# A change to a kernel

A Trainium2 kernel in raw Bass. Each change is traced through the code before it is run; then its result is given, and at the end why.

## The kernel

This version passes the check below. Parts that the changes do not touch are left out, as marked.

~~~python
from contextlib import ExitStack
import numpy as np
import concourse.bass as bass
from concourse import mybir
F32 = mybir.dt.float32
BF16 = mybir.dt.bfloat16
I32 = mybir.dt.int32
U8 = mybir.dt.uint8
ALU = mybir.AluOpType
ACT = mybir.ActivationFunctionType
AXX = mybir.AxisListType.X
B, T, D = 16, 64, 256
J, CD = 1601, 192
P = 128
TILES = B * T // P
NJ = (J + P - 1) // P
JL = J - (NJ - 1) * P
# ... lines 18 to 20 left out
XH, XD, KTOP = 4, 32, 32
# ... lines 22 to 66 left out
    c["earlier"] = np.tile((np.arange(8)[None, :] < np.arange(8)[:, None]).reshape(1, 64), (P, 1)).astype(f)
# ... lines 68 to 110 left out
def bank(v, n):
    return v.rearrange("p a b -> p (a b)")[:, 0:n]
class Own:
    def __init__(self, eng, sem):
        self.eng, self.sem, self.n = eng, sem, 0
    def mark(self, ins):
        self.n += 1
        ins.then_inc(self.sem, 1)
        return self.n
    def need(self, n):
        self.eng.wait_ge(self.sem, n)
    def step(self, ins):
        self.need(self.mark(ins))
    def end(self):
        self.need(self.n)
        self.eng.sem_clear(self.sem)
def perceiver(nc, ins, out, stages="ABCDEFG"):
    with ExitStack() as ctx:
        def sb(name, shape, dt=F32):
            return ctx.enter_context(nc.sbuf_tensor(name, shape, dt))
        S = Events(nc, ctx)
        U = 2
        X = sb("X", [P, TILES, D])
        CX = sb("CX", [P, 2, TILES * P])
        ident = sb("ident", [P, P])
        twice_eye = sb("twice_eye", [P, T])
# ... lines 137 to 142 left out
        earlier = sb("earlier", [P, 8, 8])
        pair_diag = sb("pair_diag", [P, 32])
# ... lines 145 to 157 left out
        def spare():
            carried.append(1)
            return carrier[:, len(carried) - 1:len(carried)]
# ... lines 161 to 164 left out
        PS = ctx.enter_context(nc.psum_tensor("PS", [P, 8, 512], F32))
# ... lines 166 to 175 left out
        wk1 = R1b.take(2, D)
        wv1 = R1b.take(2, D)
        wo1 = R1b.take(2, D)
# ... lines 179 to 228 left out
        xn = both(lambda: ar.take(D))
        xnT = both(lambda: ar.take(2, P))
# ... lines 231 to 272 left out
        ectx = [ar.take(2, J) for _ in range(2)]
        ehi = ar.take((3 * J + 1) // 2).bitcast(BF16)[:, 0:3 * J].rearrange("p (a b) -> p a b", a=3)
        cx16 = CX[:].rearrange("p a b -> p (a b)").bitcast(BF16)
        elo = [cx16[:, 0:J], cx16[:, J + 1:2 * J + 1],
# ... lines 277 to 279 left out
        eV = ar.take(NJ, 8, 33)
        eP = [ar.take(2 * 512) for _ in range(2)]
# ... lines 282 to 290 left out
        eo = ar.take(8, 32)
        eoT = ar.take(2, P)
        erz = ar.take(8)
        def flat(v):
            return v.rearrange("p a b -> p (a b)")
        def v_ln(dve, v, own, j, name, src, dst, ready=None):
# ... lines 297 to 374 left out
        def act_B(act, cp):
            act.wait_ge(S["A_done"], 4)
            with act.Fori(0, TILES // U) as j:
                for u in range(U):
                    act.wait_ge(S["B_ctT_psum"], j * U + u + 1)
                    cp(flat(ctT[u]), PS[:, 4 * u, 0:D]).then_inc(S["B_ctT"], 1)
                for u in range(U):
                    act.wait_ge(S["B_h_tp"], j * U + u + 1)
                    cp(flat(xnT[u]), PS[:, 4 * u + 1, 0:D]).then_inc(S["B_hT"], 1)
# ... lines 384 to 441 left out
        def pe_C(pe, mm, mm2):
            pe.wait_ge(S["wC_in"], 16 * 7)
            with pe.Fori(0, TILES // U) as j:
                n = lambda u: j * U + u + 1
                for u in range(U):
                    pe.wait_ge(S["C_end"], j * U)
                    pe.wait_ge(S["C_xn"], n(u))
                    pe_turn(pe, u, 0, xn[u]).then_inc(S["C_tp"], 1)
                for u in range(U):
                    pe.wait_ge(S["C_xnT"], n(u))
                    xs = [xnT[u][:, c, :] for c in range(2)]
                    mm2(PS[:, 4 * u + 1, 0:P], [adown[:, c, :] for c in range(2)], xs).then_inc(S["C_lat_psum"], 1)
# ... lines 454 to 478 left out
                for u in range(U):
                    pe.wait_ge(S["C_pr"], n(u))
                    for i in range(8):
                        i_ = pe.transpose(PS[:, 4 * u + i // 4, (i % 4) * P:(i % 4 + 1) * P],
                                          flat(pr[u])[:, i * P:(i + 1) * P], ident[:])
                    i_.then_inc(S["C_pr_tp"], 1)
                for u in range(U):
                    pe.wait_ge(S["C_prT"], n(u))
                    for i in range(8):
                        for b in range(2):
                            bs = slice(b * T, (b + 1) * T)
# ... lines 490 to 492 left out
                for u in range(U):
                    pe.wait_ge(S["C_oc"], n(u))
                    pe_turn(pe, u, 3, flat(oc[u])).then_inc(S["C_oc_tp"], 1)
                for u in range(U):
                    pe.wait_ge(S["C_ocT"], n(u))
                    mm2(PS[:, 4 * u, 0:D], [ocT[u][:, c, :] for c in range(2)], [ao[:, c, :] for c in range(2)]
                        ).then_inc(S["C_y_psum"], 1)
        def act_C(act, cp):
            act.wait_ge(S["C_vz0"], 1)
            with act.Fori(0, TILES // U) as j:
                n = lambda u: j * U + u + 1
                for u in range(U):
                    act.wait_ge(S["C_tp"], n(u))
                    cp(flat(xnT[u]), PS[:, 4 * u, 0:D]).then_inc(S["C_xnT"], 1)
                for u in range(U):
                    act.wait_ge(S["C_lat_psum"], n(u))
                    cp(latT[u], PS[:, 4 * u + 1, 0:P])
                    cp(lat2[u], PS[:, 4 * u + 1, 0:P].rearrange("p (b i) -> p b i", b=2).unsqueeze(2).to_broadcast([P, 2, 2, T])
                       ).then_inc(S["C_latT"], 1)
                for u in range(U):
                    act.wait_ge(S["C_qkv_psum"], n(u))
                    for h in range(2):
                        hs = slice(h * T, (h + 1) * T)
# ... lines 516 to 518 left out
                for u in range(U):
                    act.wait_ge(S["C_rot_tp"], n(u))
                    cp(flat(kTs[u]), PS[:, 4 * u + 1, 0:D]).then_inc(S["C_kT"], 1)
                for u in range(U):
                    act.wait_ge(S["C_sub"], n(u))
                    nc.scalar.activation(flat(pr[u]), flat(pr[u]), ACT.Exp).then_inc(S["C_pr"], 1)
                for u in range(U):
                    act.wait_ge(S["C_pr_tp"], n(u))
                    cp(flat(prT[u]), bank(PS[:, 4 * u:4 * u + 2, :], 8 * P)).then_inc(S["C_prT"], 1)
                for u in range(U):
                    act.wait_ge(S["C_oc_tp"], n(u))
                    cp(flat(ocT[u]), PS[:, 4 * u + 3, 0:D]).then_inc(S["C_ocT"], 1)
        def dve_C(dve, v):
# ... lines 532 to 535 left out
            with dve.Fori(0, TILES // U) as j:
                n = lambda u: j * U + u + 1
                own = Own(dve, S["dve_turn"])
                m = v_ln(dve, v, own, j, "C0", lambda u: xtile(j, u), lambda u: xn[u])
# ... lines 540 to 552 left out
                for u in range(U):
                    dve.wait_ge(S["C_rot_tp"], n(u))
                    for c in range(2):
                        i_ = v.tensor_tensor(qz[u][:, c], PS[:, 4 * u, c * P:(c + 1) * P].unsqueeze(1).to_broadcast([P, 8, P]),
                                             head_of_row[:].unsqueeze(2).to_broadcast([P, 8, P]), ALU.mult)
                    i_.then_inc(S["C_qz"], 1)
                for u in range(U):
                    dve.wait_ge(S["C_s_psum"], n(u))
                    s_ = bank(PS[:, 4 * u + 2:4 * u + 4, :], H16 * T).rearrange("p (a b) -> p a b", a=H16)
                    own.step(v.tensor_reduce(st[u][:, 0, :], s_, AXX, ALU.max))
                    v.tensor_tensor(pr[u], s_, st[u][:, 0, :].unsqueeze(2).to_broadcast([P, H16, T]), ALU.subtract
                                    ).then_inc(S["C_sub"], 1)
                for u in range(U):
                    dve.wait_ge(S["C_pr"], n(u))
                    own.step(v.tensor_reduce(st[u][:, 1, :], pr[u], AXX, ALU.add))
                    m[u] = own.mark(v.reciprocal(st[u][:, 2, :], st[u][:, 1, :]))
                for u in range(U):
                    own.need(m[u])
                    dve.wait_ge(S["C_o_psum"], n(u))
                    v.tensor_tensor(oc[u], PS[:, 4 * u + 2, 0:D].rearrange("p (a b) -> p a b", a=H16),
                                    st[u][:, 2, :].unsqueeze(2).to_broadcast([P, H16, 16]), ALU.mult).then_inc(S["C_oc"], 1)
                for u in range(U):
                    dve.wait_ge(S["C_y_psum"], n(u))
                    nc.vector.memset(spare(), 0.0)
                    v.tensor_tensor(xtile(j, u), xtile(j, u), PS[:, 4 * u, 0:D], ALU.add).then_inc(S["C_end"], 1)
                own.end()
                dve.wait_ge(S["C_end"], n(U - 1))
                v.memset(spare(), 0.0)
        def pe_D(pe, mm, mm2):
            pe.wait_ge(S["wD_in"], WD)
            with pe.Fori(0, TILES // U) as j:
                n = lambda u: j * U + u + 1
                for u in range(U):
                    pe.wait_ge(S["D_end"], j * U)
                    pe.wait_ge(S["D_xn"], n(u))
                    pe_turn(pe, u, 0, xn[u]).then_inc(S["D_tp"], 1)
                for u in range(U):
                    pe.wait_ge(S["D_xnT"], n(u))
                    mm2(PS[:, 4 * u + 1, 0:NE], [xnT[u][:, c, :] for c in range(2)], [router[:, c, :] for c in range(2)]
                        ).then_inc(S["D_logit_psum"], 1)
                def experts(u, es, turn):
                    for i, e_ in enumerate(es):
                        for w, bk in ((wgate, 2), (wup, 3)):
                            i_ = mm2(PS[:, 4 * u + bk, i * P:(i + 1) * P], [w[:, c, e_, :] for c in range(2)],
                                     [xnT[u][:, c, :] for c in range(2)])
# ... lines 598 to 600 left out
                for u in range(U):
                    pe.wait_ge(S["D_comb"], n(u))
                    pe.transpose(PS[0:NE, 4 * u + 1, 0:P], rt[u][:, 15, :], ident[:]).then_inc(S["D_comb_tp"], 1)
# ... lines 604 to 621 left out
        def act_D(act, cp):
            with act.Fori(0, TILES // U) as j:
                n = lambda u: j * U + u + 1
                for u in range(U):
                    act.wait_ge(S["D_tp"], n(u))
                    cp(flat(xnT[u]), PS[:, 4 * u, 0:D]).then_inc(S["D_xnT"], 1)
# ... lines 628 to 643 left out
        def dve_D(dve, v):
            dve.wait_ge(S["wD_in"], WD)
            with dve.Fori(0, TILES // U) as j:
                n = lambda u: j * U + u + 1
                own = Own(dve, S["dve_turn"])
                m = v_ln(dve, v, own, j, "D0", lambda u: xtile(j, u), lambda u: xn[u])
# ... lines 650 to 652 left out
                def route(u):
# ... lines 654 to 657 left out
                    own.step(v.reciprocal(r(1), r(1)))
                    own.step(tt(r(2), r(1), rbias, ALU.add))
                    pairs = r(2).rearrange("p (a b) -> p a b", b=2)
                    own.mark(tt(r(3, 0, 4).unsqueeze(2), pairs[:, :, 0:1], pairs[:, :, 1:2], ALU.max))
                    own.step(tt(r(4, 0, 4).unsqueeze(2), pairs[:, :, 0:1], pairs[:, :, 1:2], ALU.min))
                    hi = r(3, 0, 4).rearrange("p (a b) -> p a b", b=2)
                    lo = r(4, 0, 4).rearrange("p (a b) -> p a b", b=2)
                    own.mark(tt(r(5, 0, 2).unsqueeze(2), hi[:, :, 0:1], hi[:, :, 1:2], ALU.max))
                    own.mark(tt(r(6, 0, 2).unsqueeze(2), hi[:, :, 0:1], hi[:, :, 1:2], ALU.min))
                    own.step(tt(r(7, 0, 2).unsqueeze(2), lo[:, :, 0:1], lo[:, :, 1:2], ALU.max))
# ... lines 668 to 671 left out
                    own.step(tt(r(9).rearrange("p (a b) -> p a b", b=4), r(2).rearrange("p (a b) -> p a b", b=4),
                                r(8, 0, 2).unsqueeze(2).to_broadcast([P, 2, 4]), ALU.mult))
                    mine = r(9).unsqueeze(2).to_broadcast([P, 8, 8])
                    other = r(9).unsqueeze(1).to_broadcast([P, 8, 8])
# ... lines 676 to 683 left out
                    own.step(v.reciprocal(r(12, 1, 2), r(12, 0, 1)))
                    v.tensor_scalar(r(15), r(11), r(12, 1, 2), None, ALU.mult).then_inc(S["D_comb"], 1)
                def glu(u, w, turn, cb):
                    dve.wait_ge(S["D_th"], j * (3 * U) + turn * U + u + 1)
                    h_ = flat(h9[u])[:, turn * 4 * P:turn * 4 * P + w]
# ... lines 689 to 702 left out
                    glu(u, P, 2, None)
                for u in range(U):
                    dve.wait_ge(S["D_y_psum"], n(u))
                    nc.vector.memset(spare(), 0.0)
                    v.tensor_tensor(xtile(j, u), xtile(j, u), PS[:, 4 * u + 1, 0:D], ALU.add).then_inc(S["D_end"], 1)
                own.end()
                dve.wait_ge(S["D_end"], n(U - 1))
                v.memset(spare(), 0.0)
        SETS = ((0, 6), (6, 6), (12, 4))
        NPAIR = [n // 2 for _, n in SETS]
        def kset(h):
            return h // 6
        def pe_E(pe, mm, mm2):
            pe.wait_ge(S["wE_in"], WE)
            pe.wait_ge(S["E_ready"], 1)
# ... lines 718 to 767 stand in the diff
                        for m, (h0, nh) in enumerate(SETS):
                            i_ = mm2(PS[0:nh * 16, 7, m * P:(m + 1) * P], [wq1[:, c, h0 * 16:(h0 + nh) * 16] for c in range(2)],
                                     [xnT[0][:, c, :] for c in range(2)])
                        i_.then_inc(S["E_q_psum"], 1)
                    values(g, b, 2)
                    values(g, b, 3)
# ... lines 774 to 779 stand in the diff
                        m = kset(2 * p)
                        if n % 2 == 0 and (p == 0 or kset(2 * p - 2) != m):
                            pe.wait_ge(S[f"E_kst{m}"], (g + 1) * 48 * NPAIR[m])
                        if n == 1:
                            pe.wait_ge(S["E_klo"], g * 3 + 4)
                        if n >= 3:
                            pe.wait_ge(S["E_max"], g * 16 + n - 2)
                        for i in range(2):
                            js = slice((n % 2 * 2 + i) * 512, min(J, (n % 2 * 2 + i + 1) * 512))
                            i_ = mm(PS[:, slot + i, 0:js.stop - js.start], flat(eqz[0:97, 2 * p:2 * p + 2, :]), ekst[0:97, p, js],
                                    start=True, stop=True)
                        i_.then_inc(S["E_s_psum"], 1)
                        if n == 0:
                            values(g, b, 4)
                        if n == 7:
                            values(g, b, 5, (0,))
                        if n == 15:
                            values(g, b, 5, (1,))
# ... lines 798 to 801 left out
                    values(g, b, 6)
                    pe.wait_ge(S["E_mrow"], g + 1)
                    pe.wait_ge(S["E_mrow_v"], g + 1)
                    def attend(c):
                        pe.wait_ge(S["E_p"], g * NJ + c + 1)
                        if c == 0:
                            pe.wait_ge(S["E_v"], g * 7 + 8)
                        r = P if c < NJ - 1 else JL
                        for p in range(8):
                            i_ = mm(PS[0:33, 6 + p // 4, (p % 4) * P:(p % 4 + 1) * P], eV[0:r, c, p, :], eP[c % 2][0:r, p * P:(p + 1) * P],
                                    start=c == 0 and p % 4 == 0, stop=c == NJ - 1 and p % 4 == 3, skip_group_check=True)
                        i_.then_inc(S["E_pv"], 1)
                    for c in range(NJ):
                        r = P if c < NJ - 1 else JL
                        if c >= 2:
                            pe.wait_ge(S["E_p"], g * NJ + c - 1)
                        for p in range(8):
                            i_ = mm(PS[0:r, 2 * (c % 2) + p // 4, (p % 4) * P:(p % 4 + 1) * P], ekst[0:KR, p, c * P:c * P + r],
                                    flat(eqz[0:KR, 2 * p:2 * p + 2, :]), start=True, stop=True)
                        i_.then_inc(S["E_sT_psum"], 1)
# ... lines 822 to 858 stand in the diff
                        act.wait_ge(S["E_q_psum"], t + 1)
                        for m, (h0, nh) in enumerate(SETS):
                            i_ = cp(eqhi[0:nh * 16, m, :], PS[0:nh * 16, 7, m * P:(m + 1) * P], 0.25)
                        i_.then_inc(S["E_qhi"], 1)
                    values_out(g, 2)
                    values_out(g, 3)
                    high(g, 2)
                    values_out(g, 4)
                    values_out(g, 5)
                    act.wait_ge(S["E_mrow_psum"], g + 1)
                    cp(flat(eqz[96:KR, 0:8, :]), PS[96:KR, 6, :]).then_inc(S["E_mrow"], 1)
                    values_out(g, 6)
                    for c in range(NJ):
                        r = P if c < NJ - 1 else JL
                        act.wait_ge(S["E_sT_psum"], g * NJ + c + 2)
                        if c >= 2:
                            act.wait_ge(S["E_pv"], g * NJ + c)
                        nc.scalar.activation(eP[c % 2][0:r, :], bank(PS[0:r, 2 * (c % 2):2 * (c % 2) + 2, :], 1024), ACT.Exp
# ... lines 877 to 883 stand in the diff
            own.step(v.memset(ekst[96:KR, :, :], 1.0))
            own.step(v.memset(eqz[:, :, :], 1.0))
            own.step(v.memset(emax[:, :, 0:96], 0.0))
            own.step(v.memset(emax[:, :, 96:97], 1.0))
            own.step(v.tensor_copy(ident16, ident[:]))
            own.step(v.tensor_reduce(ehalf_of_row, head_of_row[:].rearrange("p (a b) -> p b a", b=2), AXX, ALU.add))
# ... lines 890 to 896 stand in the diff
                own.step(v.bn_aggr(b_[:, 6:8], b_[:, 0:6]))
                v.tensor_scalar(b_[:, 8:9], b_[:, 7:8], EPS, None, ALU.add).then_inc(S["E0_var"], 1)
# ... lines 899 to 911 stand in the diff
                        for m, (h0, nh) in enumerate(SETS):
                            rs = slice(0, nh * 16)
                            i_ = v.scalar_tensor_tensor(eqlo[rs, m, :], PS[rs, 7, m * P:(m + 1) * P], 0.25, eqhi[rs, m, :],
                                                        ALU.mult, ALU.subtract)
                        i_.then_inc(S["E_qlo"], 1)
                    if b == 0:
                        dve.wait_ge(S["E_qst"], t * 144 + 144)
                    v.memset(spare(), 0.0)
                    q_ = eqst[0:96, :, b * T:(b + 1) * T]
                    z_ = eqz[0:96, :, :].rearrange("p (a h) i -> p a h i", h=2)
                    for h in range(2):
                        i_ = v.scalar_tensor_tensor(z_[:, :, h, :], q_, valid[0:96, bass.ds(t * 2 + b, 1)],
                                                    ehalf_of_row[0:96, h:h + 1].unsqueeze(2).to_broadcast([96, 8, T]),
                                                    ALU.mult, ALU.mult)
                    i_.then_inc(S["E_qz"], 1)
                    low(g, 2)
                    for n in range(16):
                        slot = (6, 0, 2)[n % 3]
                        dve.wait_ge(S["E_s_psum"], g * 16 + n + 1)
                        v.tensor_reduce(ehalf[:, n // 2, n % 2:n % 2 + 1], bank(PS[:, slot:slot + 2, :], (1024, J - 1024)[n % 2]),
                                        AXX, ALU.max, negate=True).then_inc(S["E_max"], 1)
                    dve.wait_ge(S["E_max"], g * 16 + 16)
                    v.memset(spare(), 0.0)
                    own.step(v.tensor_tensor(enm[:, 0, :].unsqueeze(2), ehalf[:, :, 0:1], ehalf[:, :, 1:2], ALU.min))
                    for i in range(3):
                        own.step(v.tensor_copy(emax[:, :, 97 + i:98 + i], enm[:, i, :].unsqueeze(2)))
                        if i < 2:
                            own.step(v.tensor_tensor(enm[:, i + 1, :].unsqueeze(2), enm[:, i, :].unsqueeze(2),
                                                     emax[:, :, 97 + i:98 + i], ALU.subtract))
# ... lines 941 to 956 stand in the diff
            with pe.Fori(0, TILES // U) as j:
                n = lambda u: j * U + u + 1
                l = lambda w: j * LANES + w + 1
                for u in range(U):
                    pe.wait_ge(S["F_end"], j * U)
                    pe.wait_ge(S["F_xn"], n(u))
                    pe_turn(pe, u, 0, xn[u]).then_inc(S["F_tp"], 1)
                for u in range(U):
                    pe.wait_ge(S["F_xnT"], n(u))
                    xs = [xnT[u][:, c, :] for c in range(2)]
                    for w_, bk, name in ((tq, 0, "F_q_psum"), (tk, 2, "F_k_psum")):
                        for c in range(8):
                            cs = slice(c * P, (c + 1) * P)
                            i_ = mm2(PS[:, 4 * u + bk + c // 4, (c % 4) * P:(c % 4 + 1) * P],
                                     [w_[:, k, cs] for k in range(2)], xs)
                        i_.then_inc(S[name], 1)
                for u in range(U):
                    for b in range(2):
                        pe.wait_ge(S[("F_qz", "F_k")[b]], n(u))
                        for h in range(2):
                            i_ = mm2(PS[0:T, 4 * u + 2 * b + h, :], [xnT[u][:, k, b * T:(b + 1) * T] for k in range(2)],
# ... lines 978 to 988 left out
                for w in range(LANES):
                    pe.wait_ge(S["F_dT"], l(w))
                    for i in range(8):
                        i_ = pe.transpose(PS[:, 2 * w + i // 4, (i % 4) * KEYS:(i % 4 + 1) * KEYS],
                                          fdT[w][0:KEYS, i * 8:(i + 1) * 8, :].rearrange("p i h -> p (i h)"),
                                          ident[0:KEYS, 0:KEYS])
                    i_.then_inc(S["F_d_psum"], 1)
                for w in range(LANES):
                    pe.wait_ge(S["F_d"], l(w))
                    for i in range(2):
                        i_ = mm(PS[:, 2 * w + i, 0:4 * KEYS], mix[:, 0, :], flat(fd[w][:, 4 * i:4 * i + 4, :]),
# ... lines 1000 to 1007 left out
                for w in range(LANES):
                    u, b = divmod(w, 2)
                    pe.wait_ge(S["F_pT"], l(w))
                    for h in range(H16):
                        hs = slice((h % 2) * AD, (h % 2 + 1) * AD)
# ... lines 1013 to 1022 left out
        def act_F(act, cp):
            act.wait_ge(S["F_zero"], 1)
            with act.Fori(0, TILES // U) as j:
                n = lambda u: j * U + u + 1
                l = lambda w: j * LANES + w + 1
                for u in range(U):
                    act.wait_ge(S["F_tp"], n(u))
                    cp(flat(xnT[u]), PS[:, 4 * u, 0:D]).then_inc(S["F_xnT"], 1)
                for u in range(U):
                    act.wait_ge(S["F_q_psum"], n(u))
                    for bk in range(2):
                        for h in range(2):
                            hs = slice(h * AD, (h + 1) * AD)
# ... lines 1036 to 1038 left out
                for w in range(LANES):
                    u, b = divmod(w, 2)
                    act.wait_ge(S["F_v_psum"], l(w))
                    cp(fv[u][0:T, b, :], bank(PS[0:T, 2 * w:2 * w + 2, :], 1024)).then_inc(S["F_v"], 1)
# ... lines 1043 to 1048 left out
                for w in range(LANES):
                    act.wait_ge(S["F_sub"], l(w))
                    nc.scalar.activation(flat(fd[w]), flat(fd[w]), ACT.Exp).then_inc(S["F_exp"], 1)
# ... lines 1052 to 1057 left out
        def dve_F(dve, v):
# ... lines 1059 to 1062 left out
            with dve.Fori(0, TILES // U) as j:
                n = lambda u: j * U + u + 1
                l = lambda w: j * LANES + w + 1
                own = Own(dve, S["dve_turn"])
                m = v_ln(dve, v, own, j, "F0", lambda u: xtile(j, u), lambda u: xn[u])
# ... lines 1068 to 1076 left out
                for w in range(LANES):
                    dve.wait_ge(S["F_d_psum"], l(w))
                    for i in range(2):
                        i_ = v.tensor_copy(flat(fd[w][:, 4 * i:4 * i + 4, :]), PS[:, 2 * w + i, 0:4 * KEYS])
                    i_.then_inc(S["F_d"], 1)
                LATE = slice(6, 8)
                mk = [0] * LANES
                for w in range(LANES):
                    dve.wait_ge(S["F_mix_psum"], l(w))
                    for i in range(2):
                        mk[w] = own.mark(v.tensor_tensor(flat(fm[w][:, 4 * i:4 * i + 4, :]), PS[:, 2 * w + i, 0:4 * KEYS],
# ... lines 1088 to 1105 left out
                for w in range(LANES):
                    own.need(mk[w])
                    own.mark(v.tensor_scalar(fst[w][:, 8:10], f8[w][:, :, 0], -1.0, None, ALU.mult))
                    v.tensor_tensor(fd[w], fm[w], fst[w][:, 0:8].unsqueeze(2).to_broadcast([P, 8, KEYS]), ALU.subtract
# ... lines 1110 to 1118 left out
                for w in range(LANES):
                    own.need(mk[w])
                    mk[w] = own.mark(v.reciprocal(fst[w][:, 24:32], fst[w][:, 16:24]))
                for w in range(LANES):
                    own.need(mk[w])
                    v.tensor_tensor(fd[w], fd[w], fst[w][:, 24:32].unsqueeze(2).to_broadcast([P, 8, KEYS]), ALU.mult
# ... lines 1125 to 1130 left out
                for u in range(U):
                    dve.wait_ge(S["F_y_psum"], n(u))
                    v.memset(spare(), 0.0)
                    v.tensor_tensor(xtile(j, u), xtile(j, u), PS[:, 4 * u, 0:D], ALU.add).then_inc(S["F_end"], 1)
                own.end()
                dve.wait_ge(S["F_end"], n(U - 1))
                v.memset(spare(), 0.0)
        def pe_G(pe, mm, mm2):
            pe.wait_ge(S["wG_in"], 32)
            with pe.Fori(0, TILES // U) as j:
                n = lambda u: j * U + u + 1
                for u in range(U):
                    pe.wait_ge(S["G_end"], j * U)
                    pe.wait_ge(S["G_xn"], n(u))
                    pe_turn(pe, u, 0, xn[u]).then_inc(S["G_tp"], 1)
                for u in range(U):
                    pe.wait_ge(S["G_xnT"], n(u))
                    for c in range(8):
                        cs = slice(c * P, (c + 1) * P)
                        i_ = mm2(PS[:, 4 * u + 2 + c // 4, (c % 4) * P:(c % 4 + 1) * P],
                                 [w1_1[:, k, cs] for k in range(2)], [xnT[u][:, k, :] for k in range(2)])
# ... lines 1152 to 1159 left out
        def act_G(act, cp):
            with act.Fori(0, TILES // U) as j:
                n = lambda u: j * U + u + 1
                for u in range(U):
                    act.wait_ge(S["G_tp"], n(u))
                    cp(flat(xnT[u]), PS[:, 4 * u, 0:D]).then_inc(S["G_xnT"], 1)
# ... lines 1166 to 1171 left out
        def dve_G(dve, v):
            with dve.Fori(0, TILES // U) as j:
                n = lambda u: j * U + u + 1
                own = Own(dve, S["dve_turn"])
                m = v_ln(dve, v, own, j, "G0", lambda u: xtile(j, u), lambda u: xn[u])
# ... lines 1177 to 1179 left out
                for u in range(U):
                    dve.wait_ge(S["G_ffn_psum"], n(u))
                    m[u] = own.mark(v.tensor_tensor(xn[u], xn[u], PS[:, 4 * u, 0:D], ALU.add))
# ... lines 1183 to 1185 left out
                m = v_ln(dve, v, own, j, "G1", lambda u: xn[u], lambda u: work[u], m)
# ... lines 1187 to 1190 left out
                own.end()
        def pe_rest(pe, mm, mm2):
            pe.wait_ge(S["A_done"], 4)
            for ph, f in (("B", pe_B), ("C", pe_C), ("D", pe_D), ("E", pe_E), ("F", pe_F), ("G", pe_G)):
                if ph in stages:
                    f(pe, mm, mm2)
# ... lines 1197 to 1215 left out
        def tail_loads(sp, load):
# ... lines 1217 to 1255 left out
            if "E" in stages:
# ... lines 1257 to 1261 left out
                def stack_keys(g, m):
                    sp.wait_ge(S["E_klo"], g * 3 + m + 2)
                    for j in range(NPAIR[m]):
                        rs = slice(32 * j, 32 * j + 32)
                        for k, part in enumerate((ehi[rs, m, :], elo[m][rs], ehi[rs, m, :])):
                            load(ekst[32 * k:32 * k + 32, 3 * m + j, :], part, f"E_kst{m}")
                def steps(t, last):
                    for b in range(2):
                        g = t * 2 + b
                        sp.wait_ge(S["E_sT_psum"], g * NJ + 1)
# ... lines 1272 to 1274 left out
                        if b == 0:
                            sp.wait_ge(S["E_qlo"], t + 1)
                            for j in range(3):
                                rs, n = slice(32 * j, 32 * j + 32), 3 if j < 2 else 2
# ... lines 1279 to 1282 left out
                        if not last:
                            sp.wait_ge(S["E_v_psum"], g * 7 + 15)
# ... lines 1285 to 1298 left out
        def _(sp):
# ... lines 1300 to 1312 left out
            for p in range(8):
                sp.dma_start(maskbias16_dram[:, p * J:(p + 1) * J], maskrow16).then_inc(S["maskbias_out"], 16)
# ... lines 1315 to 1343 left out
            sp.dma_start(out.rearrange("(t p) d -> p t d", p=P), X[:]).then_inc(S["out"], 16)
            sp.wait_ge(S["out"], 16)
        @block.tensor
        def _(pe):
            mm = pe.matmul
            def mm2(out_, lhs, rhs):
                mm(out_, lhs[0], rhs[0], start=True, stop=False)
                return mm(out_, lhs[1], rhs[1], start=False, stop=True)
# ... lines 1352 to 1354 left out
            mm(PS[:, 0, 0:B], ones[0:B, :], small[0:B, 16:16 + B], start=True, stop=True).then_inc(S["valid_psum"], 1)
# ... lines 1356 to 1370 left out
            def score(t, r):
# ... lines 1372 to 1379 left out
                for n in range(4):
                    js = slice(n * 512, min(J, (n + 1) * 512))
# ... lines 1382 to 1407 left out
            def tile(t, first=False, last=False):
                if not last:
                    q_transposes(t + 1)
                score(t, 2)
                if not first:
                    gather(t - 1, 1)
                if not last:
                    q_product(t + 1)
                score(t, 3)
                mean(t, 0, None if last else lambda: q_context(t + 1))
                if not last:
                    score(t + 1, 0)
                gather(t, 0)
                if not last:
                    score(t + 1, 1)
                mean(t, 1)
# ... lines 1424 to 1446 left out
        def _(act):
            def cp(o, i, scale=1.0):
                return nc.scalar.activation(o, i, ACT.Copy, scale=scale)
# ... lines 1450 to 1487 left out
            def q_out(t):
                act.wait_ge(S["q_psum"], t + 1)
                for h in range(XH):
                    rs = slice(h * XD, (h + 1) * XD)
                    i_ = cp(qsplit[rs, h, :], PS[rs, 7, 0:P], 1.0 / float(np.sqrt(XD)))
                i_.then_inc(S["qsplit"], 1)
            def qctx_out(t, first=False):
# ... lines 1495 to 1498 left out
                cp(qctx[0:CD - P, 1].rearrange("p b h i -> p h b i"),
                   PS[0:CD - P, 7, :].rearrange("p (h b i) -> p h b i", h=XH, b=2)).then_inc(S["qctx"], 1)
            def copy(t, r):
                act.wait_ge(S["probs"], t * 4 + r + 1)
                act.wait_ge(S["scores_psum"], t * 4 + r + 1)
                cp(scores[r % 2], bank(PS[:, 0:4, :], J)).then_inc(S["scores_sb"], 1)
# ... lines 1505 to 1511 left out
            def mean_out(t, b):
# ... lines 1513 to 1515 left out
                cp(meanT[0:JL, 12, :], PS[0:JL, 5, 4 * T:5 * T]).then_inc(S["meanT"], 1)
            def cx_out(t, b):
# ... lines 1518 to 1520 left out
                cp(CX[0:CD - P, 1, bass.ds(t * P + b * T, T)], PS[0:CD - P, 5, 384:384 + T]).then_inc(S["cx_out"], 1)
            def tile(t, first=False, last=False):
                exps(t, 0)
                if not first:
                    mean_out(t - 1, 1)
                if not last:
                    xaT_out(t + 1)
                copy(t, 2)
                exps(t, 1)
                if not first:
                    cx_out(t - 1, 1)
                if not last:
                    q_out(t + 1)
                copy(t, 3)
                if not last:
                    qctx_out(t + 1)
                exps(t, 2)
                mean_out(t, 0)
                if not last:
                    copy(t + 1, 0)
                exps(t, 3)
                cx_out(t, 0)
                if not last:
                    copy(t + 1, 1)
# ... lines 1545 to 1558 left out
        def _(dve):
# ... lines 1560 to 1649 left out
            def normed(t):
                v.tensor_scalar(xa, X[:, bass.ds(t, 1), :].rearrange("p a b -> p (a b)"), lnA[:, 0, bass.ds(t, 1)],
                                lnA[:, 2, bass.ds(t, 1)], ALU.subtract, ALU.mult).then_inc(S["xa"], 1)
# ... lines 1653 to 1677 left out
            def lags(t, c):
                dve.wait_ge(S["kprod"], t * 2 + c + 1)
                nc.vector.memset(spare(), 0.0)
                v.tensor_reduce(kern[:, c, bass.ds(t * 8, 8)], prod, AXX, ALU.add).then_inc(S["kpart"], 1)
            def tile(t, first=False, last=False):
                own = Own(dve, S["dve_turn"])
                topk(own, t, 0, None if first else (t - 1, 3))
                if not last:
                    dve.wait_ge(S["xa_tp"], t + 1)
                    normed(t + 1)
                topk(own, t, 1, (t, 0))
                topk(own, t, 2, (t, 1))
                lags(t, 0)
                topk(own, t, 3, (t, 2))
                lags(t, 1)
                own.end()
# ... lines 1694 to 1713 left out
        def _(pool):
# ... lines 1715 to 1748 left out
            g.tensor_tensor(lnA[:, 2, :], lnA[:, 1, :], mhalf[:].to_broadcast([P, TILES]), ALU.pow).then_inc(S["A_rstd"], 1)
            powers()
            with pool.Fori(0, TILES) as t:
                own = Own(pool, S["pool_A"])
                def prob(r):
                    pool.wait_ge(S["meanT_psum"], t * 2 + r // 2 + 2)
                    pool.wait_ge(S["exps"], t * 4 + r + 1)
                    g.tensor_tensor(probs[r % 2], scores[r % 2], rest[r % 2], ALU.subtract).then_inc(S["probs"], 1)
                def lag_terms(c):
# ... lines 1758 to 1763 left out
                    g.tensor_tensor(prod, prod, prod2, ALU.subtract).then_inc(S["kprod"], 1)
# ... lines 1765 to 1833 left out
~~~

## The check

Each version is built for the chip and then run in the instruction-level simulator with its race detector on. The run must end, and the outputs must be finite and agree with the reference within bounds. A version can fail by a data race, a semaphore race, a deadlock, NaN or inf, wrong values, a read of memory that it has not written, or a refusal by the build. The simulator fills memory that was never written with NaN and refuses most reads of bytes that still belong to an earlier tile.

## Change 1, to the kernel above

~~~diff
--- before.py
+++ after.py
@@ -718,50 +718,59 @@
             pe.nop().then_inc(S["E_v_psum"], 8)
             pe.nop().then_inc(S["E_pv"], 1)
             pe.nop().then_inc(S["E_sT_psum"], 1)
-            with pe.Fori(0, TILES) as t:
-                def keys(g, b, m):
-                    h0, nh = SETS[m]
-                    pe.wait_ge(S["E_klo"], g * 3 + m + 1)
-                    for i in range(4):
-                        js = slice(i * 512, min(J, (i + 1) * 512))
-                        o = PS[0:nh * 16, i, 0:js.stop - js.start]
-                        mm(o, wk1[:, 0, h0 * 16:(h0 + nh) * 16], ectx[b][:, 0, js], start=True, stop=False)
-                        i_ = mm(o, wk1[0:CD - P, 1, h0 * 16:(h0 + nh) * 16], ectx[b][0:CD - P, 1, js], start=False, stop=True)
-                    i_.then_inc(S["E_k_psum"], 1)
-                def values(g, b, i, parts=(0, 1)):
-                    pe.wait_ge(S["E_v"], g * 7 + i)
-                    for c in [2 * i + k for k in parts if 2 * i + k < NJ]:
-                        r = P if c < NJ - 1 else JL
-                        o = PS[0:r, 4 + i % 2, (c % 2) * D:(c % 2 + 1) * D]
-                        mm(o, ectx[b][:, 0, c * P:c * P + r], wv1[:, 0, :], start=True, stop=False)
-                        i_ = mm(o, ectx[b][0:CD - P, 1, c * P:c * P + r], wv1[0:CD - P, 1, :], start=False, stop=True)
-                    if parts[-1] == 1:
-                        i_.then_inc(S["E_v_psum"], 1)
-                def token_turn(g):
-                    pe.wait_ge(S["E_acc"], g + 1)
-                    for p in range(8):
-                        i_ = mm(PS[:, 6, p * 33:(p + 1) * 33], eP[1][0:33, p * P:(p + 1) * P], ident[0:33, 0:33], start=True, stop=True)
-                    i_.then_inc(S["E_sums_psum"], 1)
-                def out_turn(g):
-                    pe.wait_ge(S["E_o"], g + 1)
-                    for c in range(2):
-                        i_ = mm(PS[:, 7, c * T:(c + 1) * T], flat(eo[:, 4 * c:4 * c + 4, :]), twice_eye[:], start=True, stop=True)
-                    i_.then_inc(S["E_oT_psum"], 1)
+            def keys(g, b, m):
+                h0, nh = SETS[m]
+                pe.wait_ge(S["E_klo"], g * 3 + m + 1)
+                for i in range(4):
+                    js = slice(i * 512, min(J, (i + 1) * 512))
+                    o = PS[0:nh * 16, i, 0:js.stop - js.start]
+                    mm(o, wk1[:, 0, h0 * 16:(h0 + nh) * 16], ectx[b][:, 0, js], start=True, stop=False)
+                    i_ = mm(o, wk1[0:CD - P, 1, h0 * 16:(h0 + nh) * 16], ectx[b][0:CD - P, 1, js], start=False, stop=True)
+                i_.then_inc(S["E_k_psum"], 1)
+            def values(g, b, i, parts=(0, 1)):
+                pe.wait_ge(S["E_v"], g * 7 + i)
+                for c in [2 * i + k for k in parts if 2 * i + k < NJ]:
+                    r = P if c < NJ - 1 else JL
+                    o = PS[0:r, 4 + i % 2, (c % 2) * D:(c % 2 + 1) * D]
+                    mm(o, ectx[b][:, 0, c * P:c * P + r], wv1[:, 0, :], start=True, stop=False)
+                    i_ = mm(o, ectx[b][0:CD - P, 1, c * P:c * P + r], wv1[0:CD - P, 1, :], start=False, stop=True)
+                if parts[-1] == 1:
+                    i_.then_inc(S["E_v_psum"], 1)
+            def token_turn(g):
+                pe.wait_ge(S["E_acc"], g + 1)
+                for p in range(8):
+                    i_ = mm(PS[:, 6, p * 33:(p + 1) * 33], eP[1][0:33, p * P:(p + 1) * P], ident[0:33, 0:33], start=True, stop=True)
+                i_.then_inc(S["E_sums_psum"], 1)
+            def out_turn(g):
+                pe.wait_ge(S["E_o"], g + 1)
+                for c in range(2):
+                    i_ = mm(PS[:, 7, c * T:(c + 1) * T], flat(eo[:, 4 * c:4 * c + 4, :]), twice_eye[:], start=True, stop=True)
+                i_.then_inc(S["E_oT_psum"], 1)
+            def product(t):
+                pe.wait_ge(S["E_oT"], t * 2 + 3)
+                mm2(PS[:, 6, 0:D], [eoT[:, c, :] for c in range(2)], [wo1[:, c, :] for c in range(2)]).then_inc(S["E_y_psum"], 1)
+            def tile(t, first=False):
                 for b in range(2):
                     g = t * 2 + b
                     pe.wait_ge(S[f"E_ctx{b}_in"], t * 32 + 32)
                     keys(g, b, 0)
                     if b == 0:
                         pe.wait_ge(S["E_xn"], t + 1)
+                        if not first:
+                            pe.wait_ge(S["E_acc"], g)
                         for c in range(2):
-                            i_ = pe.transpose(PS[:, 6, c * P:(c + 1) * P], xn[0][:, c * P:(c + 1) * P], ident[:])
+                            i_ = pe.transpose(PS[:, 7, (2 + c) * P:(3 + c) * P], xn[0][:, c * P:(c + 1) * P], ident[:])
                         i_.then_inc(S["E_tp"], 1)
-                    else:
+                    before = b == 1 or not first
+                    if before:
                         token_turn(g - 1)
                     values(g, b, 0)
-                    if b == 1:
+                    if before:
+                        pe.wait_ge(S["E_xnT"], t + 1)
                         out_turn(g - 1)
                     values(g, b, 1)
+                    if b == 0 and not first:
+                        product(t - 1)
                     keys(g, b, 1)
                     if b == 0:
                         pe.wait_ge(S["E_xnT"], t + 1)
@@ -774,6 +783,8 @@
                     keys(g, b, 2)
                     pe.wait_ge(S["E_qz"], g + 1)
                     pe.wait_ge(S["E_oT"], g + 1)
+                    if b == 0 and not first:
+                        pe.wait_ge(S["E_x"], t)
                     pe.wait_ge(S["E_bias_in"], g * 16 + 16)
                     for n in range(16):
                         p, slot = n // 2, (6, 0, 2)[n % 3]
@@ -822,37 +833,39 @@
                         if c >= 1:
                             attend(c - 1)
                     attend(NJ - 1)
-                token_turn(t * 2 + 1)
-                out_turn(t * 2 + 1)
-                pe.wait_ge(S["E_oT"], t * 2 + 3)
-                mm2(PS[:, 7, 0:D], [eoT[:, c, :] for c in range(2)], [wo1[:, c, :] for c in range(2)]).then_inc(S["E_y_psum"], 1)
+            tile(0, first=True)
+            with pe.Fori(1, TILES) as t:
+                tile(t)
+            token_turn(B - 1)
+            out_turn(B - 1)
+            product(TILES - 1)
         def act_E(act, cp):
             act.wait_ge(S["E_ready"], 1)
             for n in ("E_v", "E_oT"):
                 act.nop().then_inc(S[n], 1)
-            with act.Fori(0, TILES) as t:
-                def out_turned(g, b):
-                    act.wait_ge(S["E_oT_psum"], g + 1)
-                    cp(eoT[:, :, b * T:(b + 1) * T], PS[:, 7, 0:P].rearrange("p (c i) -> p c i", c=2)).then_inc(S["E_oT"], 1)
-                def high(g, m):
-                    rs = slice(0, SETS[m][1] * 16)
-                    act.wait_ge(S["E_k_psum"], g * 3 + m + 1)
-                    cp(ehi[rs, m, :], bank(PS[rs, 0:4, :], J)).then_inc(S["E_khi"], 1)
-                def values_out(g, i):
-                    act.wait_ge(S["E_v_psum"], g * 7 + i + 9)
-                    n_ = 2 if i < NJ // 2 else 1
-                    r = P if n_ == 2 else JL
-                    cp(eV[0:r, 2 * i:2 * i + n_, :, 0:32],
-                       PS[0:r, 4 + i % 2, 0:n_ * D].rearrange("p (c a d) -> p c a d", c=n_, d=32)).then_inc(S["E_v"], 1)
+            def out_turned(g, b):
+                act.wait_ge(S["E_oT_psum"], g + 1)
+                cp(eoT[:, :, b * T:(b + 1) * T], PS[:, 7, 0:P].rearrange("p (c i) -> p c i", c=2)).then_inc(S["E_oT"], 1)
+            def high(g, m):
+                rs = slice(0, SETS[m][1] * 16)
+                act.wait_ge(S["E_k_psum"], g * 3 + m + 1)
+                cp(ehi[rs, m, :], bank(PS[rs, 0:4, :], J)).then_inc(S["E_khi"], 1)
+            def values_out(g, i):
+                act.wait_ge(S["E_v_psum"], g * 7 + i + 9)
+                n_ = 2 if i < NJ // 2 else 1
+                r = P if n_ == 2 else JL
+                cp(eV[0:r, 2 * i:2 * i + n_, :, 0:32],
+                   PS[0:r, 4 + i % 2, 0:n_ * D].rearrange("p (c a d) -> p c a d", c=n_, d=32)).then_inc(S["E_v"], 1)
+            def tile(t, first=False):
                 for b in range(2):
                     g = t * 2 + b
                     high(g, 0)
                     if b == 0:
                         act.wait_ge(S["E_tp"], t + 1)
-                        cp(flat(xnT[0]), PS[:, 6, 0:D]).then_inc(S["E_xnT"], 1)
+                        cp(flat(xnT[0]), PS[:, 7, D:2 * D]).then_inc(S["E_xnT"], 1)
                     values_out(g, 0)
-                    if b == 1:
-                        out_turned(g - 1, 0)
+                    if b == 1 or not first:
+                        out_turned(g - 1, 1 - b)
                     values_out(g, 1)
                     high(g, 1)
                     if b == 0:
@@ -877,7 +890,10 @@
                                              ).then_inc(S["E_p"], 1)
                     act.wait_ge(S["E_pv"], g * NJ + NJ + 1)
                     cp(eP[1][0:33, :], bank(PS[0:33, 6:8, :], 1024)).then_inc(S["E_acc"], 1)
-                out_turned(t * 2 + 1, 1)
+            tile(0, first=True)
+            with act.Fori(1, TILES) as t:
+                tile(t)
+            out_turned(B - 1, 1)
         def dve_E(dve, v):
             own = Own(dve, S["dve_E0"])
             dve.wait_ge(S["wE_in"], WE)
@@ -890,7 +906,22 @@
             own.step(v.memset(eV[:, :, :, 32:33], 1.0))
             v.nop().then_inc(S["E_ready"], 1)
             v.nop().then_inc(S["E_klo"], 1)
-            with dve.Fori(0, TILES) as t:
+            def low(g, m):
+                rs = slice(0, SETS[m][1] * 16)
+                dve.wait_ge(S["E_khi"], g * 3 + m + 1)
+                v.tensor_tensor(elo[m][rs], bank(PS[rs, 0:4, :], J), ehi[rs, m, :], ALU.subtract).then_inc(S["E_klo"], 1)
+            def sums_out(own, g):
+                dve.wait_ge(S["E_sums_psum"], g + 1)
+                o_ = PS[:, 6, 0:8 * 33].rearrange("p (a d) -> p a d", d=33)
+                own.step(v.reciprocal(erz.unsqueeze(2), o_[:, :, 32:33]))
+                own.step(v.tensor_tensor(eo, o_[:, :, 0:32], erz.unsqueeze(2).to_broadcast([P, 8, 32]), ALU.mult))
+                v.tensor_tensor(eo, eo, pair_diag[:].unsqueeze(1).to_broadcast([P, 8, 32]), ALU.mult).then_inc(S["E_o"], 1)
+            def x_out(t):
+                dve.wait_ge(S["E_y_psum"], t + 1)
+                v.memset(spare(), 0.0)
+                x_ = X[:, bass.ds(t, 1), :].rearrange("p a b -> p (a b)")
+                v.tensor_tensor(x_, x_, PS[:, 6, 0:D], ALU.add).then_inc(S["E_x"], 1)
+            def tile(t, first=False):
                 own = Own(dve, S["dve_turn"])
                 b_ = bn[0]
                 own.step(v.bn_stats(b_[:, 0:6], X[:, bass.ds(t, 1), :].rearrange("p a b -> p (a b)")))
@@ -899,13 +930,13 @@
                 dve.wait_ge(S["E0_rstd"], t + 1)
                 v.tensor_scalar(xn[0], X[:, bass.ds(t, 1), :].rearrange("p a b -> p (a b)"), b_[:, 6:7], b_[:, 9:10],
                                 ALU.subtract, ALU.mult).then_inc(S["E_xn"], 1)
-                def low(g, m):
-                    rs = slice(0, SETS[m][1] * 16)
-                    dve.wait_ge(S["E_khi"], g * 3 + m + 1)
-                    v.tensor_tensor(elo[m][rs], bank(PS[rs, 0:4, :], J), ehi[rs, m, :], ALU.subtract).then_inc(S["E_klo"], 1)
                 for b in range(2):
                     g = t * 2 + b
+                    if b == 1 or not first:
+                        sums_out(own, g - 1)
                     low(g, 0)
+                    if b == 0 and not first:
+                        x_out(t - 1)
                     low(g, 1)
                     if b == 0:
                         dve.wait_ge(S["E_qhi"], t + 1)
@@ -941,16 +972,14 @@
                     v.nop().then_inc(S["E_maxes"], 1)
                     dve.wait_ge(S["E_mrow_psum"], g + 1)
                     v.tensor_copy(flat(eqz[96:KR, 8:16, :]), PS[96:KR, 7, :]).then_inc(S["E_mrow_v"], 1)
-                    dve.wait_ge(S["E_sums_psum"], g + 1)
-                    o_ = PS[:, 6, 0:8 * 33].rearrange("p (a d) -> p a d", d=33)
-                    own.step(v.reciprocal(erz.unsqueeze(2), o_[:, :, 32:33]))
-                    own.step(v.tensor_tensor(eo, o_[:, :, 0:32], erz.unsqueeze(2).to_broadcast([P, 8, 32]), ALU.mult))
-                    v.tensor_tensor(eo, eo, pair_diag[:].unsqueeze(1).to_broadcast([P, 8, 32]), ALU.mult).then_inc(S["E_o"], 1)
-                dve.wait_ge(S["E_y_psum"], t + 1)
-                v.memset(spare(), 0.0)
-                x_ = X[:, bass.ds(t, 1), :].rearrange("p a b -> p (a b)")
-                own.step(v.tensor_tensor(x_, x_, PS[:, 7, 0:D], ALU.add))
                 own.end()
+            tile(0, first=True)
+            with dve.Fori(1, TILES) as t:
+                tile(t)
+            own = Own(dve, S["dve_turn"])
+            sums_out(own, B - 1)
+            own.end()
+            x_out(TILES - 1)
         LANES = 2 * U
         def pe_F(pe, mm, mm2):
             pe.wait_ge(S["wF_in"], WF)
~~~

### Trace

1. The diff, hunk by hunk.
   - PE: `keys`, `values`, `token_turn` and `out_turn` move out of the loop. `product(t)` is new and writes bank 6, columns 0:256 (it was bank 7). `tile(t, first)` replaces the loop body.
   - PE at b=0: the xn transposes move from bank 6 to bank 7, columns 256:512, behind `E_acc`. `token_turn(g-1)`, `out_turn(g-1)` (behind `E_xnT`) and `product(t-1)` now run inside the next tile.
   - PE before the scores: a new wait on `E_x`.
   - PE end: tile 0 is peeled, then `Fori(1, TILES)`, then the last turn and product.
   - ACT: helpers move, xnT is copied from bank 7, `out_turned(g-1, 1-b)` runs at b=0 too, tile 0 is peeled and one last turn follows.
   - DVE: `low`, `sums_out` and `x_out` become helpers. `sums_out(g-1)` comes before `low(g,0)`, `x_out(t-1)` between `low(g,0)` and `low(g,1)`. X's add increments `E_x` in place of `own.step`.

2. Transposes into bank 7. Could they overwrite accumulators still being read? For t=1, g=2: `pe.wait_ge(S["E_acc"], g)` needs 2, and ACT increments `E_acc` once per g after copying banks 6:8, so g=0 and g=1 are copied. DVE's `E_mrow_v` read of bank 7 precedes the attends, because PE waits for it. In tile 0 the wait is absent, but PE waits for `E_ready`, which DVE issues after its D work. Columns (2+c)*128 end at 512, inside the bank. The ordering holds.

3. `token_turn(g-1)` writes bank 6 after `E_acc` >= g, while ACT may copy xnT from bank 7. The banks differ. `out_turn(g-1)` then writes bank 7, columns 0:128. Would that collide with ACT's xnT read of the same bank? `pe.wait_ge(S["E_xnT"], t + 1)` stands directly before it, so ACT's copy is complete. At b=1 that wait is already met.

4. The q product writes bank 7, columns 0:384, at b=0. Could ACT's `out_turned` still be reading 0:128? `product(t-1)` waits `E_oT` >= (t-1)*2+3 = 2t+1. The nop gives 1 and turns 0..2t-1 give 2t. At t=1 it needs 3: nop, g=0, g=1. `product` precedes `keys(g, b, 1)` and the q product on PE, so the copy is done. In tile 0 there was no turn at b=0.

5. `product(t-1)` overwrites bank 6. Its previous reader is DVE's `sums_out(g-1)`. PE's `out_turn` waited `E_o` >= g, incremented by the last instruction of `sums_out`, after `own.step` has finished both bank-6 reads. Closed.

6. `x_out(t-1)` reads bank 6 after `E_y_psum` >= t; the nth product gives n, so t=1 needs 1. The next PE writer of bank 6 is score n=0 with slot 6. PE waits `E_x` >= t, and `x_out(t-1)` makes the count t. At t=7 that is 7. Between these, PE writes banks 0-3, 4, 5 and 7 only. At b=1 the last reader is `sums_out`, covered by `E_o` before `out_turn`. Bank 7 before n=0: the qhi and qlo reads precede `E_qz`, which PE awaits, and `E_oT` >= g+1 covers the turn at b=1.

7. Deadlock, t=1, b=0. DVE: xn, then `sums_out(1)` awaiting `E_sums_psum` 2. PE: `keys` 0 needs `E_klo` 7 = nop + 6 lows, met; then `E_xn` 2, `E_acc` 2, transposes, `token_turn(1)`, values 0, `E_xnT` 2. ACT: `high(2,0)`, xnT, values 0, `out_turned(1,1)`. DVE raises `E_o`, PE turns, ACT raises `E_oT` to 3, PE does values 1 and `product(0)`, then waits `E_klo` 8 from `low(2,0)`, which precedes `x_out` on DVE. `x_out(0)` gets `E_y_psum` 1 and runs; `low(2,1)` needs `E_khi` from ACT's `high(2,1)`, after `keys` 1. Each waiter's source is earlier in the order, so no cycle. At the end: `E_acc` 16, `E_o` 16, `E_oT` 17 = nop + 16, `E_y_psum` 8, all reached.

8. SBUF reuse.
   - `eP[1]` is read by `token_turn(g-1)`; ACT's next write is the exp of c=1, behind `E_sT_psum` of a later PE matmul. The TensorE page of the Trainium skill states matmuls complete in program order.
   - `eo` is rewritten by `sums_out(g)` after `E_sums_psum`, a PE increment later than `out_turn(g-1)`.
   - `eoT` halves: g-1=2t-1 goes to 1-b=1, g-1=2t goes to 0. `product(t-1)` reads both before `out_turn(2t)` signals ACT's next write.
   - xn[0], rewritten by DVE at t+1, was read by transposes whose q result DVE has already awaited.
   - `eqz` rows 0:96 are rewritten after `sums_out(g-1)`, which follows PE's last read.

9. Does DVE lack a wait for X after `own.step` was dropped? `x_out(t-1)` writes X tile t-1, while bn_stats reads tile t+1 at the nearest. Phase F reads tile 7 only at j=3. The Vector page of the Trainium skill warns that its DRAIN does not secure a same-engine read-after-write. Many completion waits on later DVE and PE instructions come first: F's `own.need`, and PE's `F_y_psum` rounds with `F_end`. The PSUM page calls the VectorE queue strict FIFO, so a later completion also covers `x_out(7)`. PE's F writes to bank 6 come after `F_xn`, made by DVE after that read. For tiles 0..6, PE's wait on `E_x` orders them as well.

10. The own counter. Each `tile` makes a fresh `Own` and ends with `own.end()`, which waits for its count and clears. The tail makes another after the last clear. `sums_out` takes it as an argument. `E_x` has one incrementing engine and one waiting engine, so no foreign increment can meet it.

11. `spare()` takes one carrier column per textual call. Printed E calls go from 5 to 10 (4 per traced tile, one loop `x_out`, one tail `x_out`), not counting hidden ones. The carrier width and the `Events` table are in left-out lines; no printed line shows a limit reached. New matmul operands have the shapes they had before, and `bass.ds(0, 1)` slices a constant legally.

12. Open PSUM groups: the c=12 attends stop in banks 6 and 7 before transposes or turns start there, and every new group opens with a start matmul. `product`'s two matmuls are adjacent in bank 6. No partial sum is cleared.

13. The riskiest new access is the bank-6 product read by `x_out` against score n=0, closed by `pe.wait_ge(S["E_x"], t)`; next is bank 7 shared by xnT, the turn and q, closed by `E_xnT` and `E_oT`. The remaining doubt is in unseen sizes. The expected outcome is a pass.

Verdict before the run: it passes the check (chance of passing: 82 in 100).

### Result

The version passed the check.

## Why change 1 passed

A near version failed with a data race:

~~~text
PsumBankConflict: PSUM bank conflict (core 0): Activation READ(PS) and the earlier PE WRITE(PS) both use PSUM bank 7, partitions 0-31, and nothing orders them: the earlier instruction is PE instruction #3157 and engine Activation is only synchronized with PE instructions through #3147.
Prior Instruction I-2257 :  PE Matmult out=[dt.float32@PS_set+3968:[[4096, 128], [1, 128]]] in=[dt.float32@ident_set:[[128, 128], [1, 128]], dt.float32@arena_set+128:[[25060, 128], [1, 128]]] start_tensor_calc=True stop_tensor_calc=True is_transpose=True tile_size=(128, 128) tile_position=(0, 0)  update:S[phase_1_15]++1
[cut]
~~~

From that version to this one:

~~~diff
--- before.py
+++ after.py
@@ -757,4 +757,6 @@
                     if b == 0:
                         pe.wait_ge(S["E_xn"], t + 1)
+                        if not first:
+                            pe.wait_ge(S["E_acc"], g)
                         for c in range(2):
                             i_ = pe.transpose(PS[:, 7, (2 + c) * P:(3 + c) * P], xn[0][:, c * P:(c + 1) * P], ident[:])
~~~

The weakest place is bank 7 at the head of each tile with b=0. Change 1 moves the xn transposes to `PS[:, 7, (2 + c) * P:(3 + c) * P]`, columns 256:512. That region still holds a quarter of the attend sums of the tile before (p = 6 and 7, half of bank 7), which ACT reads with `cp(eP[1][0:33, :], bank(PS[0:33, 6:8, :], 1024))`. In the old loop the tile ended with `token_turn` and the product, behind `E_acc` and `E_oT`, before the next transposes. The new order defers them, so `pe.wait_ge(S["E_acc"], g)` must do that work: at t=1 it needs 2, and ACT's copies for g=0 and g=1 give 2.

The near version differs in those two lines alone. Its message names a PE write at offset 3968 = 7*512 + 384, the c=1 transpose. ACT had synchronized only through #3147. Eight `keys` matmuls and two transposes reach #3157, so #3147 is likely the last attend matmul and the ACT read likely the `E_acc` copy. `keys` needs `E_klo` and the context load, and `E_xn` comes from DVE; none of these follows that copy.

The rule is in the message, and the Trainium skill's PSUM page agrees: two engines on one bank and quadrant at once collide. Here the transposes would also overwrite unread sums. A chip run is not run.

The trace in hindsight. Step 2 decided it: it found the accumulator risk and closed it with `E_acc` >= g, the exact line the near version lacks.

Step 9's "bn_stats reads tile t+1 at the nearest" holds for the reads that follow `x_out(t-1)`; the bn_stats ahead of it in the same trip reads X tile t, which also differs from tile t-1.

Step 11 is false in "one carrier column per textual call": `spare()` appends at each traced call, so the single line in `x_out` takes two columns. The total of 10 is right.

Step 11 rested on the left-out carrier width and `Events`; the pass settles both for the build and simulator. Step 9's mapping of tile 7 to j=3 rests on the left-out `xtile`.

To carry over. When a PSUM write moves to another bank and the drain of the previous trip is deferred, find the last engine still reading that bank and check that a wait that covers that read, such as one on that reader's own increment, stands before the write.
